# A change to a kernel

A Trainium2 kernel in Tile for eight cores. Each change is traced through the code before it is run; then its result is given, and at the end why.

## The inputs

The reference program's inputs, by name, type and shape, before any split over the cores:

~~~text
x: bfloat16 [16, 128, 96, 96]
L0_conv_ln1_w: bfloat16 [128]
L0_conv_ln1_b: bfloat16 [128]
L0_conv_wq: bfloat16 [128, 128]
L0_conv_wk: bfloat16 [128, 128]
L0_conv_wv: bfloat16 [128, 128]
L0_conv_wp: bfloat16 [128, 128]
L0_conv_ln2_w: bfloat16 [128]
L0_conv_ln2_b: bfloat16 [128]
L0_conv_w_in: bfloat16 [512, 128, 1, 1]
L0_conv_w_dw: bfloat16 [512, 1, 3, 3]
L0_conv_w_out: bfloat16 [128, 512, 1, 1]
~~~

## The kernel

This version passes the check below.

~~~python
import concourse.bass as bass
import concourse.tile as tile
from concourse import mybir
from concourse.libnrt import PhysicalAddress, logical_to_physical_core_id
from concourse.kernels.custom_comms.operand import get_peer_info
F32 = mybir.dt.float32
BF = mybir.dt.bfloat16
H16 = mybir.dt.float16
I32 = mybir.dt.int32
ALU = mybir.AluOpType
ACTF = mybir.ActivationFunctionType
ENG = mybir.EngineType
AX = mybir.AxisListType
C, H, W = 128, 96, 96
NT = H * W
IMGS = 2
NCH = 6
CR = H // NCH
CT = CR * W
HT = 384
TT = CT // 128
NB = 4
VW = 100
EPS = 1e-5
P = "L0_conv_"
def input_shard_spec():
    return {"x": (("core_a", "core_b", "hbm"), None, None, None)}
def kernel(tc, ins, outs):
    nc = tc.nc
    x, out = ins["x"], outs[0]
    V, S, G, PE, SP = nc.vector, nc.scalar, nc.gpsimd, nc.tensor, nc.sync
    NK = IMGS * NCH
    chunks = [(i, k) for i in range(IMGS) for k in range(NCH)]
    recv = nc.dram_tensor("recv", [NK, 7, 128, CT], BF)
    import contextlib
    with contextlib.ExitStack() as ctx:
        const = ctx.enter_context(tc.tile_pool(name="const", bufs=1))
        work = ctx.enter_context(tc.tile_pool(name="work", bufs=2))
        psum = ctx.enter_context(tc.tile_pool(name="psum", bufs=2, space=bass.MemoryType.PSUM))
        turn = [0]
        def pair(dt=F32):
            w = 512 if dt == F32 else 1024
            turn[0] += 1
            return psum.tile([128, 2, w], dt, name="pair", tag=f"pair{turn[0] % 3}", bufs=1)
        def one(dt=F32):
            w = 512 if dt == F32 else 1024
            return psum.tile([128, w], dt, name="one", tag="one", bufs=1)
        xs = [const.tile([128, NT], BF, name=f"x{i}") for i in range(IMGS)]
        def load_x(n):
            i, k = chunks[n]
            xi = x[i].rearrange("c h w -> c (h w)")
            SP.dma_start(out=xs[i][:, k * CT:(k + 1) * CT], in_=xi[:, k * CT:(k + 1) * CT])
        wqkv = const.tile([128, 4, 128], BF, name="wqkv")
        w_in = work.tile([128, NB, 128], BF, name="w_in", tag="fe", bufs=1)
        w_dw = const.tile([128, NB, 3, 3], BF, name="w_dw")
        w_out = work.tile([128, 512], BF, name="w_out", tag="X", bufs=1)
        lnp_b = const.tile([128, 4], BF, name="lnp_b")
        load_x(0)
        load_x(1)
        SP.dma_start(out=w_in[:], in_=ins[P + "w_in"].rearrange("(b o) i p q -> o b (i p q)", b=NB))
        SP.dma_start(out=w_dw[:], in_=ins[P + "w_dw"].rearrange("(b o) i y z -> o b (i y) z", b=NB))
        load_x(2)
        for n, key in enumerate(("ln1_w", "ln1_b", "ln2_w", "ln2_b")):
            SP.dma_start(out=lnp_b[:, n:n + 1], in_=ins[P + key].rearrange("(c o) -> c o", o=1))
        load_x(3)
        for n, key in enumerate(("wq", "wk", "wv", "wp")):
            SP.dma_start(out=wqkv[:, n, :], in_=ins[P + key][:, :])
        load_x(4)
        SP.dma_start(out=w_out[:], in_=ins[P + "w_out"].rearrange("o i p q -> o (i p q)"))
        for n in range(5, NK):
            load_x(n)
        ident = const.tile([128, 128], BF, name="ident")
        identf = const.tile([128, 128], F32, name="identf")
        identh = const.tile([128, 128], H16, name="identh")
        G.memset(identf[:], 0.0)
        G.affine_select(out=identf[:], in_=identf[:], compare_op=ALU.not_equal, fill=1.0, base=0,
                        pattern=[[-1, 128]], channel_multiplier=1)
        cmat = const.tile([128, 128], BF, name="cmat")
        V.tensor_scalar(out=cmat[:], in0=identf[:], scalar1=-1.0 / 128, scalar2=None, op0=ALU.add)
        V.tensor_copy(out=ident[:], in_=identf[:])
        V.tensor_copy(out=identh[:], in_=identf[:])
        onesd = const.tile([128, 1], BF, name="onesd")
        V.memset(onesd[:], 1.0 / 128)
        onesf = const.tile([128, 1], F32, name="onesf")
        V.memset(onesf[:], 1.0)
        nhalf = const.tile([128, TT], F32, name="nhalf")
        G.memset(nhalf[:], -0.5)
        mask = const.tile([128, 8, 16], F32, name="mask")
        G.memset(mask[:], 0.0)
        G.affine_select(out=mask[:], in_=mask[:], compare_op=ALU.is_ge, fill=-1e30, base=0,
                        pattern=[[-16, 8], [0, 16]], channel_multiplier=1)
        G.affine_select(out=mask[:], in_=mask[:], compare_op=ALU.is_ge, fill=-1e30, base=15,
                        pattern=[[16, 8], [0, 16]], channel_multiplier=-1)
        lnp = const.tile([128, 4], F32, name="lnp")
        ln1w, ln1b, ln2w, ln2b = (lnp[:, n:n + 1] for n in range(4))
        st_ = {}
        def ln_center(key, src, p):
            if p == 0:
                st_[key] = [work.tile([128, CT], BF, name="xc", bufs=3)]
            xc = st_[key][0]
            ps = pair()
            for h in range(2):
                o = (2 * p + h) * HT
                PE.matmul(ps[:, h, 0:HT], lhsT=cmat[:], rhs=src[:, o:o + HT], start=True, stop=True)
            S.copy(xc[:, 2 * p * HT:2 * (p + 1) * HT].rearrange("c (h t) -> c h t", h=2), ps[:, :, 0:HT])
        def ln_square(key, first):
            xc = st_[key][0]
            sq = work.tile([128, CT], BF, name="sq", bufs=2)
            if first:
                V.tensor_tensor(out=sq[:], in0=xc[:], in1=xc[:], op=ALU.mult)
            else:
                S.activation(sq[:], xc[:], ACTF.Square)
            st_[key].append(sq)
        def ln_rstd(key, first):
            xc, sq = st_[key]
            vp = one()
            for j in range(TT):
                PE.matmul(vp[:, j:j + 1], lhsT=sq[:, j * 128:(j + 1) * 128], rhs=onesd[:], start=True, stop=True)
            ve = work.tile([128, TT], F32, name="ve", bufs=3)
            V.tensor_scalar(out=ve[:], in0=vp[:, 0:TT], scalar1=EPS, scalar2=None, op0=ALU.add)
            r = work.tile([128, TT], F32, name="r", bufs=3)
            if first:
                S.activation(r[:], ve[:], ACTF.Sqrt)
                V.reciprocal(ve[:], r[:])
                r = ve
            else:
                G.tensor_tensor(out=r[:], in0=ve[:], in1=nhalf[:], op=ALU.pow)
            R = work.tile([128, TT, 128], BF, name="R", bufs=2)
            G.tensor_copy(out=R[:], in_=r[:].unsqueeze(2).to_broadcast([128, TT, 128]))
            st_[key] = [xc, R]
        def ln_apply(key, dst, p):
            xc, R = st_.pop(key) if p else st_[key]
            ps = pair()
            for h in range(2):
                for t in range(3):
                    PE.matmul(ps[:, h, t * 128:(t + 1) * 128], lhsT=R[:, (2 * p + h) * 3 + t, :],
                              rhs=ident[:], start=True, stop=True)
            sl = slice(2 * p * HT, 2 * (p + 1) * HT)
            V.tensor_tensor(out=dst[:, sl].rearrange("c (h t) -> c h t", h=2),
                            in0=xc[:, sl].rearrange("c (h t) -> c h t", h=2),
                            in1=ps[:, :, 0:HT], op=ALU.mult)
        zb = [const.tile([128, H + 2, W], BF, name=f"z{i}") for i in range(IMGS)]
        for i in range(IMGS):
            G.memset(zb[i][:, 0, :], 0.0)
            G.memset(zb[i][:, H + 1, :], 0.0)
        def zrows(i, k):
            return zb[i][:, 1 + k * CR:1 + (k + 1) * CR, :].rearrange("c h w -> c (h w)")
        def xcols(i, k):
            return xs[i][:, k * CT:(k + 1) * CT]
        XW = 132
        gps, xTs = {}, {}
        def p1_a(n):
            for p in range(2):
                ln_center(n, xcols(*chunks[n]), p)
        def p1_sq(n):
            ln_square(n, True)
        def p1_b(n):
            ln_rstd(n, True)
        def p1_c0(n):
            ln_apply(n, zrows(*chunks[n]), 0)
        def p1_c1(n):
            ln_apply(n, zrows(*chunks[n]), 1)
        def p1_d(n):
            zz = zrows(*chunks[n])
            ps = pair(BF)
            for j in range(TT):
                PE.transpose(ps[:, j // 6, (j % 6) * 128:(j % 6 + 1) * 128], zz[:, j * 128:(j + 1) * 128], ident[:])
            xT = xTs[n] = work.tile([128, TT, XW], BF, name="xT", tag="Sm", bufs=3)
            V.memset(xT[:, :, 128:129], 1.0)
            S.copy(xT[:, :, 0:128].rearrange("p (a b) c -> p a b c", a=2),
                   ps[:, :, 0:768].rearrange("p a (b c) -> p a b c", c=128))
        def p1_e(n):
            i, k = chunks[n]
            xT = xTs.pop(n)
            if k == 0:
                gps[i] = psum.tile([128, 512], F32, name="gram", tag="gram", bufs=1)
            for j in range(TT):
                PE.matmul(gps[i][:, 0:129], lhsT=xT[:, j, 0:128], rhs=xT[:, j, 0:129],
                          start=k == 0 and j == 0, stop=k == NCH - 1 and j == TT - 1)
        aw = {}
        def attn_weights():
            V.tensor_copy(out=lnp[:], in_=lnp_b[:])
            tp = pair(BF)
            for n in range(4):
                PE.transpose(tp[:, 0, n * 128:(n + 1) * 128], wqkv[:, n, :], ident[:])
            wT = work.tile([128, 2, 128], F32, name="wqkT", tag="pr", bufs=1)
            V.tensor_copy(out=wT[:], in_=tp[:, 0, 0:256].rearrange("p (a b) -> p a b", a=2))
            wpT = const.tile([128, 128], F32, name="wpT")
            V.tensor_copy(out=wpT[:], in_=tp[:, 0, 384:512])
            wvf = const.tile([128, 128], F32, name="wvf")
            V.tensor_copy(out=wvf[:], in_=wqkv[:, 2, :])
            aT = const.tile([128, 256], F32, name="aT")
            V.tensor_scalar(out=aT[:], in0=wT[:].rearrange("p a b -> p (a b)"), scalar1=ln1w, scalar2=None, op0=ALU.mult)
            bp = one()
            PE.matmul(bp[0:1, 0:256], lhsT=ln1b, rhs=wT[:].rearrange("p a b -> p (a b)"), start=True, stop=True)
            brow = const.tile([1, 256], F32, name="brow")
            V.tensor_copy(out=brow[:], in_=bp[0:1, 0:256])
            aw.update(wpT=wpT, wvf=wvf, aT=aT, brow=brow)
        mts = {}
        def attention(i):
            aT, brow, wpT, wvf = (aw[n] for n in ("aT", "brow", "wpT", "wvf"))
            gs = work.tile([128, 129], F32, name="gs", bufs=1)
            V.tensor_copy(out=gs[:], in_=gps[i][:, 0:129])
            ps = one()
            PE.matmul(ps[0:1, 0:128], lhsT=gs[:, 128:129], rhs=identf[:], start=True, stop=True)
            srow = work.tile([1, 128], F32, name="srow", bufs=1)
            V.tensor_copy(out=srow[:], in_=ps[0:1, 0:128])
            yield
            ps = one()
            PE.matmul(ps[:, 0:256], lhsT=gs[:, 0:128], rhs=aT[:], start=True, stop=False)
            PE.matmul(ps[:, 0:256], lhsT=srow[:], rhs=brow[:], start=False, stop=True)
            qk = work.tile([128, 256], F32, name="qk", bufs=1)
            V.tensor_copy(out=qk[:], in_=ps[:, 0:256])
            yield
            ps = one()
            PE.matmul(ps[0:1, 0:256], lhsT=gs[:, 128:129], rhs=aT[:], start=True, stop=True)
            qk0 = work.tile([1, 256], F32, name="qk0", bufs=1)
            V.scalar_tensor_tensor(out=qk0[:], in0=brow[:], scalar=float(NT), in1=ps[0:1, 0:256], op0=ALU.mult, op1=ALU.add)
            pr = work.tile([128, 256], F32, name="pr", tag="pr", bufs=1)
            V.tensor_tensor(out=pr[:], in0=qk[:], in1=aT[:], op=ALU.mult)
            pr0 = work.tile([1, 256], F32, name="pr0", bufs=1)
            V.tensor_tensor(out=pr0[:], in0=qk0[:], in1=brow[:], op=ALU.mult)
            yield
            ps = one()
            for n in range(2):
                PE.matmul(ps[:, n:n + 1], lhsT=pr[:, n * 128:(n + 1) * 128], rhs=onesf[:], start=True, stop=False)
                PE.matmul(ps[:, n:n + 1], lhsT=pr0[:, n * 128:(n + 1) * 128], rhs=onesf[0:1, :], start=False, stop=True)
            n2 = work.tile([128, 2], F32, name="n2", bufs=1)
            V.tensor_scalar(out=n2[:], in0=ps[:, 0:2], scalar1=1e-24, scalar2=None, op0=ALU.max)
            rn = work.tile([128, 2], F32, name="rn", bufs=1)
            G.tensor_tensor(out=rn[:], in0=n2[:], in1=nhalf[:, 0:2], op=ALU.pow)
            rq = work.tile([128, 1], F32, name="rq", bufs=1)
            V.tensor_scalar(out=rq[:], in0=rn[:, 0:1], scalar1=0.25, scalar2=None, op0=ALU.mult)
            yield
            ps = one()
            PE.matmul(ps[:, 0:128], lhsT=qk[:, 128:256], rhs=aT[:, 0:128], start=True, stop=False)
            PE.matmul(ps[:, 0:128], lhsT=qk0[:, 128:256], rhs=brow[:, 0:128], start=False, stop=True)
            st = work.tile([128, 128], F32, name="st", tag="st", bufs=1)
            V.tensor_scalar(out=st[:], in0=ps[:, 0:128], scalar1=rn[:, 1:2], scalar2=None, op0=ALU.mult)
            yield
            ps = one()
            PE.matmul(ps[:, 0:128], lhsT=st[:], rhs=identf[:], start=True, stop=True)
            lg = work.tile([128, 128], F32, name="lg", tag="lg", bufs=1)
            V.scalar_tensor_tensor(out=lg[:], in0=ps[:, 0:128], scalar=rq[:], in1=mask[:].rearrange("p a b -> p (a b)"),
                                   op0=ALU.mult, op1=ALU.add)
            mx = work.tile([128, 1], F32, name="mx", bufs=1)
            V.tensor_reduce(out=mx[:], in_=lg[:], axis=AX.X, op=ALU.max, negate=True)
            ex = work.tile([128, 128], F32, name="ex", bufs=1)
            sm = work.tile([128, 1], F32, name="sm", bufs=1)
            S.activation(ex[:], lg[:], ACTF.Exp, bias=mx[:], accum_out=sm[:])
            rs = work.tile([128, 1], F32, name="rs", bufs=1)
            V.reciprocal(rs[:], sm[:])
            at = work.tile([128, 128], F32, name="at", tag="lg", bufs=1)
            V.tensor_scalar(out=at[:], in0=ex[:], scalar1=rs[:], scalar2=None, op0=ALU.mult)
            yield
            ps = one()
            PE.matmul(ps[:, 0:128], lhsT=at[:], rhs=wpT[:], start=True, stop=True)
            t1 = work.tile([128, 128], F32, name="t1", tag="st", bufs=1)
            V.tensor_copy(out=t1[:], in_=ps[:, 0:128])
            yield
            ps = one()
            PE.matmul(ps[:, 0:128], lhsT=wvf[:], rhs=t1[:], start=True, stop=True)
            mf = work.tile([128, 128], F32, name="mf", bufs=1)
            V.tensor_copy(out=mf[:], in_=ps[:, 0:128])
            mt = const.tile([128, 128], BF, name=f"mt{i}")
            V.tensor_scalar(out=mt[:], in0=ps[:, 0:128], scalar1=ln1w, scalar2=None, op0=ALU.mult)
            yield
            ps = one()
            PE.matmul(ps[:, 0:1], lhsT=mf[:], rhs=ln1b, start=True, stop=True)
            cst = const.tile([128, 1], F32, name=f"cst{i}")
            V.tensor_copy(out=cst[:], in_=ps[:, 0:1])
            mts[i] = (mt, cst)
            yield
        UT = const.tile([128, NB, 18, 128], H16, name="UT")
        woT = const.tile([128, NB, 128], BF, name="woT")
        def ffn_weights():
            wf = const.tile([128, NB, 3, 3], F32, name="wf")
            V.tensor_copy(out=wf[:], in_=w_dw[:])
            u = const.tile([128, NB, 6, 3], F32, name="u")
            g0, g1, g2 = (wf[:, :, n, :] for n in range(3))
            t = const.tile([128, NB, 3], F32, name="ut")
            def ts(o, i0, s):
                V.tensor_scalar(out=o, in0=i0, scalar1=s, scalar2=None, op0=ALU.mult)
            def stt(o, i0, s, i1):
                V.scalar_tensor_tensor(out=o, in0=i0, scalar=s, in1=i1, op0=ALU.mult, op1=ALU.add)
            ts(u[:, :, 0, :], g0, 0.25)
            V.tensor_tensor(out=t[:], in0=g0, in1=g2, op=ALU.add)
            ts(t[:], t[:], -1.0 / 6)
            stt(u[:, :, 1, :], g1, -1.0 / 6, t[:])
            stt(u[:, :, 2, :], g1, 1.0 / 6, t[:])
            t2 = const.tile([128, NB, 3], F32, name="ut2")
            ts(t2[:], g0, 1.0 / 24)
            stt(t2[:], g2, 1.0 / 6, t2[:])
            stt(u[:, :, 3, :], g1, 1.0 / 12, t2[:])
            stt(u[:, :, 4, :], g1, -1.0 / 12, t2[:])
            V.tensor_copy(out=u[:, :, 5, :], in_=g2)
            for b in range(NB):
                for g in range(3):
                    wu = work.tile([128, 6, 128], H16, name="wu", tag="h768", bufs=2)
                    ug = u[:, b, 2 * g:2 * g + 2, :].rearrange("p a b -> p (a b)")
                    G.tensor_tensor(out=wu[:], in0=w_in[:, b, :].unsqueeze(1).to_broadcast([128, 6, 128]),
                                    in1=ug.unsqueeze(2).to_broadcast([128, 6, 128]), op=ALU.mult)
                    yield
                    ps = pair(H16)[:, 0, :]
                    for n in range(6):
                        PE.transpose(ps[:, n * 128:(n + 1) * 128], wu[:, n, :], identh[:])
                    S.copy(UT[:, b, g * 6:(g + 1) * 6, :].rearrange("p a c -> p (a c)"), ps[:, 0:768])
            tp = one(BF)
            for b in range(NB):
                PE.transpose(tp[:, b * 128:(b + 1) * 128], w_out[:, b * 128:(b + 1) * 128], ident[:])
            V.tensor_copy(out=woT[:].rearrange("p a b -> p (a b)"), in_=tp[:, 0:512])
        def p2_a(n, p):
            i, k = chunks[n]
            mt, cst = mts[i]
            zz, xk = zrows(i, k), xcols(i, k)
            ps = pair()
            for h in range(2):
                o = (2 * p + h) * HT
                PE.matmul(ps[:, h, 0:HT], lhsT=mt[:], rhs=zz[:, o:o + HT], start=True, stop=True)
            xv = xk[:, 2 * p * HT:2 * (p + 1) * HT].rearrange("c (h t) -> c h t", h=2)
            V.scalar_tensor_tensor(out=xv, in0=ps[:, :, 0:HT], scalar=cst[:], in1=xv, op0=ALU.add, op1=ALU.add)
        def p2_b(n, p):
            ln_center(("2", n), xcols(*chunks[n]), p)
        def p2_sq(n, first=False):
            ln_square(("2", n), first)
        def p2_c(n, first=False):
            ln_rstd(("2", n), first)
        def p2_d(n, p, eng=G):
            zz = zrows(*chunks[n])
            ln_apply(("2", n), zz, p)
            if p:
                eng.tensor_scalar(out=zz, in0=zz, scalar1=ln2w, scalar2=ln2b, op0=ALU.mult, op1=ALU.add)
        Vt = [const.tile([128, 6, 4, VW], H16, name=f"V{n}") for n in range(2)]
        for t in Vt:
            G.memset(t[:, :, :, 0:2], 0.0)
            G.memset(t[:, :, :, 98:100], 0.0)
        def v_chunk(n, eng=G):
            i, k = chunks[n]
            vt = Vt[n % 2]
            z = zb[i]
            r0 = k * CR
            def fourth_rows(r):
                return z[:, r:r + 13, :][:, 0:13:4, :]
            def vo(j):
                return vt[:, j, :, 2:98]
            z4 = work.tile([128, 2, 4, W], H16, name="z4", tag="h768", bufs=2)
            fe = work.tile([128, 2, 4, W], H16, name="fe", tag="fe", bufs=1)
            for e in range(2):
                V.tensor_scalar(out=z4[:, e], in0=fourth_rows(r0 + 1 + e), scalar1=4.0, scalar2=None, op0=ALU.mult)
            for e in range(2):
                V.tensor_tensor(out=fe[:, e], in0=fourth_rows(r0 + 3 + e), in1=z4[:, e], op=ALU.subtract)
            eng.tensor_tensor(out=vo(1), in0=fe[:, 1], in1=fe[:, 0], op=ALU.add)
            eng.tensor_tensor(out=vo(2), in0=fe[:, 1], in1=fe[:, 0], op=ALU.subtract)
            yield
            D = work.tile([128, 4, 4, W], H16, name="D", bufs=1)
            V.tensor_tensor(out=D[:].rearrange("c i t w -> c t i w"),
                            in0=z[:, r0 + 2:r0 + 18, :].rearrange("c (t i) w -> c t i w", i=4),
                            in1=z[:, r0:r0 + 16, :].rearrange("c (t i) w -> c t i w", i=4), op=ALU.subtract)
            D2 = work.tile([128, 4, W], H16, name="D2", bufs=1)
            V.tensor_scalar(out=D2[:], in0=D[:, 1], scalar1=2.0, scalar2=None, op0=ALU.mult)
            eng.tensor_tensor(out=vo(3), in0=D[:, 2], in1=D2[:], op=ALU.add)
            eng.tensor_tensor(out=vo(4), in0=D[:, 2], in1=D2[:], op=ALU.subtract)
            yield
            D4 = work.tile([128, 2, 4, W], H16, name="D4", tag="h768", bufs=2)
            V.tensor_scalar(out=D4[:], in0=D[:, 0:2], scalar1=4.0, scalar2=None, op0=ALU.mult)
            for n, j in enumerate((0, 5)):
                V.tensor_tensor(out=vo(j), in0=D[:, 2 + n], in1=D4[:, n], op=ALU.subtract)
            yield
        h3s, sms = {}, {}
        def unit(n, b, g):
            if b == 0 and g == 0:
                h3s[n] = work.tile([128, 4, NB, HT], BF, name="h3", tag="h3", bufs=2)
            if b % 2 == 0 and g == 0:
                sms[n, b // 2] = work.tile([128, 6, 2, HT], H16, name="Sm", tag="Sm", bufs=3)
            vt, Sm = Vt[n % 2], sms[n, b // 2]
            low = Sm[:, 0:4].rearrange("c (a e) b t -> c a e b t", e=2)
            js, dst = (((1, 2), low[:, :, 0, b % 2]), ((3, 4), low[:, :, 1, b % 2]), ((5, 0), Sm[:, 4:6, b % 2]))[g]
            ps = pair()
            for h, j in enumerate(js):
                for dx in range(3):
                    PE.matmul(ps[:, h, 0:HT], lhsT=UT[:, b, j * 3 + dx, :], rhs=vt[:, j, :, 1 + dx:97 + dx],
                              start=dx == 0, stop=dx == 2)
            S.copy(dst, ps[:, :, 0:HT])
        def combine(n, s, b=None):
            Sm = sms[n, s]
            w = HT if b is not None else 2 * HT
            Q = work.tile([128, 5, 2 * HT], H16, name="Q", bufs=1)[:, :, 0:w]
            X = work.tile([128, 2, 2 * HT], H16, name="X", tag="X", bufs=1)[:, :, 0:w]
            M = Sm[:, :, b, :] if b is not None else Sm[:].rearrange("c s b t -> c s (b t)")
            V.tensor_tensor(out=Q[:, 0:3:2], in0=M[:, 0:2], in1=M[:, 2:4], op=ALU.subtract)
            G.tensor_scalar(out=X[:, 0], in0=Q[:, 2], scalar1=2.0, scalar2=0.0, op0=ALU.mult, op1=ALU.add)
            yield
            V.tensor_tensor(out=Q[:, 1:5:3], in0=M[:, 0:2], in1=M[:, 2:4], op=ALU.add)
            G.tensor_scalar(out=X[:, 1], in0=Q[:, 4], scalar1=4.0, scalar2=0.0, op0=ALU.mult, op1=ALU.add)
            yield
            V.tensor_scalar(out=Q[:, 3], in0=Q[:, 2], scalar1=8.0, scalar2=None, op0=ALU.mult)
            yield
            V.tensor_tensor(out=M[:, 2:4], in0=Q[:, 0:2], in1=Q[:, 3:5], op=ALU.add)
            yield
            V.tensor_tensor(out=M[:, 4:6], in0=M[:, 2:4], in1=M[:, 4:6], op=ALU.add)
            yield
            V.tensor_tensor(out=M[:, 0:2], in0=Q[:, 0:2], in1=X, op=ALU.add)
            yield
        def gelu(n, s, e, b=None):
            Sm = sms[n, s]
            bs = slice(0, 2) if b is None else slice(b, b + 1)
            S.activation(h3s[n][:, 2 * e:2 * e + 2, 2 * s + bs.start:2 * s + bs.stop, :], Sm[:, 4 * e:4 * e + 2, bs], ACTF.Gelu)
        def project(n, p):
            i, k = chunks[n]
            h3 = h3s[n]
            xr = xcols(i, k).rearrange("c (t i w) -> c i t w", i=4, w=W)
            slots, rows = (((3, 2), slice(0, 4, 3)), ((0, 1), slice(1, 3)))[p]
            ps = pair()
            for h, q in enumerate(slots):
                for b in range(NB):
                    PE.matmul(ps[:, h, 0:HT], lhsT=woT[:, b, :], rhs=h3[:, q, b, :], start=b == 0, stop=b == NB - 1)
            V.tensor_tensor(out=xr[:, rows], in0=ps[:, :, 0:HT].rearrange("c a (t w) -> c a t w", w=W),
                            in1=xr[:, rows], op=ALU.add)
        def project_rows(n):
            i, k = chunks[n]
            h3 = h3s[n]
            pss = [pair(), pair()]
            def mm(p, b):
                for h in range(2):
                    t = slice((2 * p + h) * W, (2 * p + h + 1) * W)
                    PE.matmul(pss[p][:, h, 0:W], lhsT=woT[:, b, :], rhs=h3[:, 3, b, t], start=b == 0, stop=False)
                    PE.matmul(pss[p][:, h, W:4 * W].rearrange("c (i w) -> c i w", w=W), lhsT=woT[:, b, :],
                              rhs=h3[:, 0:3, b, t], start=False, stop=b == NB - 1)
            for b in range(NB - 1):
                for p in range(2):
                    mm(p, b)
            yield
            for p in range(2):
                mm(p, NB - 1)
                xv = xcols(i, k)[:, 2 * p * HT:2 * (p + 1) * HT].rearrange("c (h t) -> c h t", h=2)
                V.tensor_tensor(out=xv, in0=pss[p][:, :, 0:HT], in1=xv, op=ALU.add)
                yield
        outv = out.rearrange("n c h w -> n c (h w)")
        def peer_of(arm, rank):
            return PhysicalAddress.from_phys(
                logical_to_physical_core_id(arm.logical - arm.logical % 8 + rank, arm.node_id_4), node_id=arm.node_id_4)
        ND = NK - 2
        HC = CT // 2
        pieces = [(n, 0, CT) for n in range(ND)] + [(n, p * HC, HC) for n in range(ND, NK) for p in range(2)]
        spare = [zb[0][:].rearrange("c h w -> c (h w)"), xs[0], zb[1][:].rearrange("c h w -> c (h w)")]
        places = [[(0, 0, 7)], [(1, 0, 7)], [(2, 0, 7)], [(0, 7, 5), (1, 7, 2)]]
        lands = [t[:, 0:12 * HC] for t in spare]
        def landing(q):
            if q < ND:
                return [recv[q, r] for r in range(7)]
            return [spare[t][:, (a + r) * HC:(a + r + 1) * HC] for t, a, w in places[q - ND] for r in range(w)]
        def send(cc, q):
            n, o, w = pieces[q]
            i, k = chunks[n]
            ob = xcols(i, k)[:, o:o + w]
            sem = cc.sems[q if q < ND else q - ND]
            for arm in tc.SwitchCoreId([ENG.Pool, ENG.SP]):
                rank = arm.logical % 8
                if rank:
                    peer = get_peer_info(arm.pa, peer_of(arm, 0))
                    cc.remote_dma(landing(q)[rank - 1], ob, remote_sem=sem, pid=peer.peer_pid,
                                  routing_id=peer.peer_routing_id, dma_engine_mask=peer.peer_dma_mask)
                else:
                    SP.dma_start(out=outv[i, :, k * CT + o:k * CT + o + w], in_=ob)
                    if q in (0, ND):
                        cc.wait_entry_barrier(synchronizes=[recv[0]] if q == 0 else lands)
        def collect(cc, q):
            n, o, w = pieces[q]
            i, k = chunks[n]
            sem = cc.sems[q if q < ND else q - ND]
            for arm in tc.SwitchCoreId([ENG.Pool, ENG.SP]):
                if arm.logical % 8 == 0:
                    total = sum(get_peer_info(peer_of(arm, r), arm.pa).peer_dma_mask.bit_count() for r in range(1, 8))
                    dst = outv.rearrange("(r a) c t -> a r c t", a=IMGS)[i, 1:8, :, k * CT + o:k * CT + o + w]
                    if q < ND:
                        cc.wait_inc(sem, total, acquire=[recv[q]])
                        SP.dma_start(out=dst, in_=recv[q])
                        continue
                    srcs = [spare[t][:, a * HC:(a + m) * HC] for t, a, m in places[q - ND]]
                    cc.wait_inc(sem, total, acquire=srcs)
                    r = 0
                    for (_, _, m), src in zip(places[q - ND], srcs):
                        SP.dma_start(out=dst[r:r + m].rearrange("r c t -> c r t"), in_=src.rearrange("c (r t) -> c r t", r=m))
                        r += m
        def run(gen, steps):
            for _ in range(steps):
                if next(gen, gen) is gen:
                    return
        weights = ffn_weights()
        att = [attention(0), attention(1)]
        T2 = 12
        ENGS = {ENG.PE, ENG.Activation, ENG.DVE, ENG.Pool}
        with tc.manual_schedule(engines=ENGS):
            for t in range(T2 + 5):
                if t == 3:
                    attn_weights()
                def p1(d, stage):
                    if 0 <= t - d < NK:
                        stage(t - d)
                def p2(d, stage, *args):
                    if 0 <= t - T2 - d < 3:
                        stage(t - T2 - d, *args)
                def side(k):
                    if 10 <= t < T2:
                        run(att[0], 1)
                    if t >= NK + 4 and k > 2:
                        run(att[1], 1)
                p2(0, p2_a, 0)
                p2(0, p2_a, 1)
                p1(0, p1_a)
                side(0)
                p2(1, p2_b, 0)
                p2(1, p2_b, 1)
                if t < T2 + 5:
                    p2(3, p2_d, 0, V)
                p1(2, p1_c0)
                side(1)
                p2(2, p2_c, True)
                p1(1, p1_b)
                side(2)
                p1(3, p1_d)
                side(3)
                p2(3, p2_d, 1, V)
                p1(2, p1_c1)
                p2(1, p2_sq, True)
                p1(0, p1_sq)
                side(4)
                p1(4, p1_e)
                side(5)
                if t >= 6:
                    run(weights, 1 if t < T2 - 2 else 2)
                if t == T2 - 1:
                    run(att[0], 99)
            run(weights, 99)
            run(v_chunk(0, V), 9)
            with contextlib.ExitStack() as open_cc:
                cc = open_cc.enter_context(tc.collective(replica_groups=[list(range(8))], shared_outs=[recv[:]], sems=ND))
                prev = iter(())
                def finish(m):
                    project(m, 1)
                    if m < ND:
                        send(cc, m)
                    else:
                        for p in range(2):
                            send(cc, m + p)
                EARLY = NK - 3
                for n in range(NK - 1):
                    m2 = n + 2 if n + 2 < NK else None
                    m3 = n + 3 if n + 3 < NK else None
                    vg = v_chunk(n + 1)
                    def at():
                        if n < 2:
                            run(att[1], 1)
                    unit(n, 0, 0)
                    run(prev, 2)
                    if m3:
                        p2_a(m3, 0)
                    at()
                    unit(n, 0, 1)
                    run(prev, 1)
                    if m3:
                        p2_a(m3, 1)
                    run(prev, 1)
                    unit(n, 0, 2)
                    if n:
                        gelu(n - 1, 0, 1)
                    at()
                    if m2:
                        p2_d(m2, 0)
                    run(prev, 1)
                    if 1 < n <= EARLY:
                        project(n - 2, 0)
                    unit(n, 1, 0)
                    if m2:
                        p2_d(m2, 1)
                    run(prev, 1)
                    unit(n, 1, 1)
                    if m3:
                        p2_b(m3, 0)
                    if n:
                        gelu(n - 1, 0, 0)
                    at()
                    unit(n, 1, 2)
                    run(vg, 1)
                    if n:
                        gelu(n - 1, 1, 1)
                    if 1 < n <= EARLY:
                        finish(n - 2)
                    run(vg, 1)
                    if m3:
                        p2_b(m3, 1)
                    unit(n, 2, 0)
                    comb = combine(n, 0)
                    run(comb, 1)
                    run(comb, 1)
                    at()
                    unit(n, 2, 1)
                    if m3:
                        p2_sq(m3)
                    run(vg, 1)
                    run(comb, 1)
                    unit(n, 2, 2)
                    if n:
                        gelu(n - 1, 1, 0)
                    run(comb, 1)
                    if n >= EARLY:
                        project(n - 1, 0)
                    unit(n, 3, 0)
                    run(comb, 1)
                    at()
                    if n > 1:
                        collect(cc, n - 2)
                    if n >= EARLY:
                        finish(n - 1)
                    unit(n, 3, 1)
                    if m3:
                        p2_c(m3)
                    run(comb, 1)
                    prev = combine(n, 1)
                    unit(n, 3, 2)
                n = NK - 1
                collect(cc, ND - 1)
                open_cc.close()
                cc = open_cc.enter_context(tc.collective(replica_groups=[list(range(8))], shared_outs=lands, sems=4,
                                                         stream="tail"))
                unit(n, 0, 0)
                run(prev, 3)
                gelu(n - 1, 0, 1)
                unit(n, 0, 1)
                run(prev, 1)
                unit(n, 0, 2)
                run(prev, 2)
                gelu(n - 1, 0, 0)
                unit(n, 1, 0)
                unit(n, 1, 1)
                gelu(n - 1, 1, 1)
                unit(n, 1, 2)
                gelu(n - 1, 1, 0)
                comb = combine(n, 0)
                run(comb, 2)
                unit(n, 2, 0)
                project(n - 1, 0)
                unit(n, 2, 1)
                finish(n - 1)
                run(comb, 9)
                unit(n, 2, 2)
                for p in range(2):
                    collect(cc, ND + p)
                unit(n, 3, 0)
                gelu(n, 0, 1)
                unit(n, 3, 1)
                gelu(n, 0, 0)
                comb = combine(n, 1, 0)
                run(comb, 3)
                unit(n, 3, 2)
                run(comb, 9)
                for e in (1, 0):
                    gelu(n, 1, e, 0)
                run(combine(n, 1, 1), 9)
                out_rows = project_rows(n)
                run(out_rows, 1)
                for e in (1, 0):
                    gelu(n, 1, e, 1)
                for p in range(2):
                    run(out_rows, 1)
                    send(cc, ND + 2 + p)
                for p in range(2):
                    collect(cc, ND + 2 + p)
~~~

## The check

Each version is built for the chip and then run in the instruction-level simulator with its race detector on. The run must end, and the outputs must be finite and agree with the reference within bounds. A version can fail by a data race, a semaphore race, a deadlock, NaN or inf, wrong values, a read of memory that it has not written, or a refusal by the build. The simulator fills memory that was never written with NaN and refuses most reads of bytes that still belong to an earlier tile. Tile gives a tile its slot at its first write; tiles of one tag take their slots in the order in which the code first writes them, while other ready work may be reordered; a deadlock over slots is found when the kernel is built.

## Change 1, to the kernel above

~~~diff
--- before.py
+++ after.py
@@ -56,9 +56,9 @@
         w_out = work.tile([128, 512], BF, name="w_out", tag="X", bufs=1)
         lnp_b = const.tile([128, 4], BF, name="lnp_b")
         load_x(0)
-        load_x(1)
         SP.dma_start(out=w_in[:], in_=ins[P + "w_in"].rearrange("(b o) i p q -> o b (i p q)", b=NB))
         SP.dma_start(out=w_dw[:], in_=ins[P + "w_dw"].rearrange("(b o) i y z -> o b (i y) z", b=NB))
+        load_x(1)
         load_x(2)
         for n, key in enumerate(("ln1_w", "ln1_b", "ln2_w", "ln2_b")):
             SP.dma_start(out=lnp_b[:, n:n + 1], in_=ins[P + key].rearrange("(c o) -> c o", o=1))
@@ -488,20 +488,21 @@
                     return
         weights = ffn_weights()
         att = [attention(0), attention(1)]
-        T2 = 12
+        T2 = NK + 2
         ENGS = {ENG.PE, ENG.Activation, ENG.DVE, ENG.Pool}
         with tc.manual_schedule(engines=ENGS):
-            for t in range(T2 + 5):
-                if t == 3:
+            for t in range(T2 + 4):
+                if t == 4:
                     attn_weights()
                 def p1(d, stage):
                     if 0 <= t - d < NK:
                         stage(t - d)
                 def p2(d, stage, *args):
-                    if 0 <= t - T2 - d < 3:
-                        stage(t - T2 - d, *args)
+                    for m in range(3):
+                        if t - T2 - d == m // 2:
+                            stage(m, *args)
                 def side(k):
-                    if 10 <= t < T2:
+                    if NK <= t < T2:
                         run(att[0], 1)
                     if t >= NK + 4 and k > 2:
                         run(att[1], 1)
@@ -511,8 +512,7 @@
                 side(0)
                 p2(1, p2_b, 0)
                 p2(1, p2_b, 1)
-                if t < T2 + 5:
-                    p2(3, p2_d, 0, V)
+                p2(3, p2_d, 0, V)
                 p1(2, p1_c0)
                 side(1)
                 p2(2, p2_c, True)
@@ -527,8 +527,7 @@
                 side(4)
                 p1(4, p1_e)
                 side(5)
-                if t >= 6:
-                    run(weights, 1 if t < T2 - 2 else 2)
+                run(weights, 2 if t in (1, 2) or t > T2 else 1 if t == 0 or t == 3 or t >= T2 else 0)
                 if t == T2 - 1:
                     run(att[0], 99)
             run(weights, 99)
~~~

### Trace

1. Hunks in order.
   - Load order: `load_x(1)` moves behind the `w_in` and `w_dw` loads on SP; it touches `xs[0]`, `w_in` (tag "fe") and `w_dw`.
   - `T2` goes from 12 to `NK + 2` = 14, and the loop from 17 trips to 18 (t = 0..17).
   - `attn_weights()` moves from t = 3 to t = 4.
   - `p2` starts chunks 0 and 1 together and chunk 2 one trip later; it touches tags "xc", "sq", "ve", "R", "pair" and "one".
   - `side` starts `att[0]` at t = 12 instead of t = 10; it touches `gps[0]` (PSUM tag "gram") and tag "one".
   - The guard on `p2_d` is dropped.
   - `weights` runs at t = 0..3 and from t = 14; it touches tag "h768" and `UT`.

2. Loads. `w_in` and `w_dw` are now read at t = 0 by `V.tensor_copy(out=wf[:], in_=w_dw[:])` and the first `wu` product. Both are written by DMAs issued above under the same names, and Tile puts a wait on each read. `w_in` owns the single slot of tag "fe" until its last read; `fe` is first written in `v_chunk(0, V)`, after `run(weights, 99)`. Closed.

3. Count of `weights` steps: t = 0 gives 1, t = 1 and 2 give 2 each, t = 3 gives 1: six. For t = 4..13 the argument is 0, so `range(0)` does nothing. t = 14 gives 1, and t = 15, 16, 17 give 2 each: 13 in all. There are 12 yields (4 × 3), so the thirteenth call writes `woT`. The sixth `wu` lives from t = 3 to t = 14 in one of two "h768" slots; no other tile of that tag is written in between. `identh`, read by the transposes, is written before the loop. Closed.

4. `attn_weights()` at t = 4 fills `aw`, first read when `attention(0)` starts at t = 12. The "pr" slot used by `wqkT` is next written in that attention. `lnp` is written at t = 4, and `ln1w`/`ln1b` are first read there too. Closed.

5. `p2` indices.
   - t = 14: `p2_a` for chunks 0 and 1.
   - t = 15: `p2_a(2)`, with `p2_b` and `p2_sq` for 0 and 1.
   - t = 16: `p2_c` for 0 and 1, `p2_b(2)`, `p2_sq(2)`.
   - t = 17: `p2_d` for 0 and 1, `p2_c(2)`.
   - `p2_d(2)` would fall at t = 18, outside the loop, but the main loop at n = 0 has m2 = 2 and calls it. No chunk is skipped or done twice.
   - "xc" needs three slots and has three; "sq" needs two and has two.

6. Does tag "R" (bufs=2) stand it? At t = 17 the order is `p2_d(0,0)`, `p2_d(1,0)`, `p2_c(2)`, one step of `att[1]` at side(3), `p2_d(0,1)`, `p2_d(1,1)`. The Pool copy into R(2) waits for R(0), whose last reader is the PE matmul of `p2_d(0,1)`. The fourth step of `att[1]` puts `rn` on Pool behind that copy, and DVE's `rq` waits for `rn`. PE itself needs neither: its "pair" slot for `p2_d(0,1)` was last read by a ScalarE copy of `weights` at t = 16, and its "one" slot was read by DVE before `rq`. PE goes on, R(0) is released, and Pool and DVE follow. The lines show a stall here and no cycle.

7. Is `mts[0]` there for `p2_a(0)` at t = 14? `side` gives six steps at t = 12 and more at t = 13, followed by `run(att[0], 99)` at t = 13. The nine yields are passed. Closed as to program order.

8. The "gram" slot. `gps[i] = psum.tile([128, 512], F32, name="gram", tag="gram", bufs=1)` has one slot for both images. `p1(4, p1_e)` runs chunk t − 4. Chunk 5, the last of image 0, is at t = 9. Chunk 6 is (1, 0), so at t = 10 `gps[1]` is created and its first matmul is the first write. It needs the slot of `gps[0]`, which is released only after every accessor of `gps[0]`.

9. Who reads `gps[0]` last? `V.tensor_copy(out=gs[:], in_=gps[i][:, 0:129])`, the head of `attention(0)`. Before the change, `10 <= t` put that copy at t = 10, side(0), ahead of `p1_e` in the same trip. Now `NK <= t` with NK = 12 puts it at t = 12, side(0). So the first write of `gps[1]` on PE at t = 10 waits for a DVE instruction written two trips later.

10. Can DVE reach that copy while PE stands at t = 10? `tc.manual_schedule(engines=ENGS)` holds PE, Activation, DVE and Pool to the written order. At t = 11, DVE has `p1(2, p1_c0)` on chunk 9: in `ln_apply` the multiply reads `in1=ps[:, :, 0:HT]`, written by PE matmuls of t = 11. Those stand behind the blocked gram matmul. The DVE copy of t = 12 stands behind that multiply. The Trainium skill also calls the VectorE queue strict FIFO and says TensorE matmuls keep program order, so the hardware would not slip past either.

11. Might some other line release the slot? Image 0's gram is read only by that `gs` copy, and the tag has `bufs=1`. The cycle is PE gram(1) at t = 10 → DVE `gs` copy at t = 12 → DVE multiply at t = 11 → PE `ln_apply` at t = 11 → PE gram(1). Nothing in it depends on timing.

12. Weighing. The R stall of step 6 resolves. The loads and the `weights` steps hold. The gram cycle is certain on every schedule that keeps the stated engine order, and a deadlock over slots is found at the build, before any value is computed. The forecast is a deadlock on the "gram" slot, between TensorE at t = 10 and VectorE at t = 12.

Verdict before the run: it deadlocks (chance of passing: 4 in 100).

### Result

The version deadlocked.

~~~text
concourse.bass_interp.DeadlockException: Deadlock detected!
Tile gram_926 (needed by I-927, InstMatmult from kernel.py::178) is waiting for a slot of tag 'gram' (without tag= or offset=, a tile's tag is its name) of pool 'psum' (bufs=1); all of that tag's slots are held by gram_475.
If the tiles on a line above must be live at the same time, raise bufs= for their tag or give some of them another tag.
Core 0, ins I-928, InstMatmult from kernel.py::178 deadlocked waiting for instruction I-927, InstMatmult from kernel.py::178 to start in instruction I-928
Core 0, ins I-929, InstMatmult from kernel.py::178 deadlocked waiting for instruction I-928, InstMatmult from kernel.py::178 to start in instruction I-929
Core 0, ins I-937, InstMatmult from kernel.py::178 deadlocked waiting for instruction I-936, InstMatmult from kernels/tile_own_3
~~~

## Trying a fix

Steps 8 to 11 found it. gram_926, whose first write is I-927, is `gps[1]`; gram_475, holding the tag's one slot (bufs=1), is `gps[0]`, released by the `gs` copy. `NK <= t` set it off. The last message line is cut.

~~~diff
--- before.py
+++ after.py
@@ -503,5 +503,5 @@
                             stage(m, *args)
                 def side(k):
-                    if NK <= t < T2:
+                    if (t == 10 and k == 0) or NK <= t < T2:
                         run(att[0], 1)
                     if t >= NK + 4 and k > 2:
~~~

Only the first attention step returns to t = 10, side(0): its `gs` copy follows chunk 5 at t = 9 and precedes chunk 6's `p1_e`, so the slot frees. Eight yields remain for t = 12 and 13, which give twelve steps before `p2_a(0)` at t = 14. `gs` and `srow` merely live longer. The gram deadlock may have hidden another stall; the R wait of step 6 is the main candidate, and its recount shows no cycle. Chance of passing: 88 in 100.

The patched version passed the check.

The run confirms that one attention step at t = 10, ahead of `p1_e`, frees the slot in time, and that the wait of step 6 does not deadlock; it was not run on a chip. The patch cures the fault for the check and keeps the hunks of the change. It gives up the delay of that one step: `gs` and `srow` are held from t = 10 while the other steps wait for t = 12.

## Why change 1 failed

Where engines keep the written order, the last read of a single-slot tile must not stand behind work that waits for the slot's next tile. The order comes from `tc.manual_schedule(engines=ENGS)`, and the single slot from `bufs=1` on the tag. Before the change, `10 <= t` and the place of `side(0)` ahead of `p1_e` put the `gs` copy before the first matmul of image 1.

On a chip. The build stops while the instructions are being ordered, so no program exists and nothing reaches a chip.

The trace in hindsight. Steps 8 to 11 decided it and hold. The counts hold on recounting: 6 + 7 = 13 `weights` calls against 12 yields, nine yields in `attention`, 18 trips. The open doubt of step 6, the stall on tag "R" at t = 17, is settled as harmless for the check: the patched version keeps those lines and passed.

To carry over. When a change moves a consumer to later trips of a manually ordered loop, find for each `bufs=1` tile it reads the trip in which the next tile of that tag is first written. A last read written before that is safe in this respect. One written later is safe only if neither it nor anything ahead of it on its engine waits, directly or through other engines, for that first write or for work behind it, as with tag "R" in step 6.
